# Building the kept-edge chunk-to-block map on ScalarE during edge compaction, with the load order at the layer boundary rearranged

A Trainium2 kernel in raw Bass, reviewed for correctness before it was run.

## The reference

~~~python
import numpy as np
import jax
import jax.numpy as jnp
def _softmax(x, axis=-1):
    return jax.nn.softmax(x, axis=axis)
def _gelu(x):
    return jax.nn.gelu(x, approximate=True)
def _silu(x):
    return jax.nn.silu(x)
def _sigmoid(x):
    return jax.nn.sigmoid(x)
def _layernorm(x, axis=-1, eps=1e-05):
    m = jnp.mean(x, axis=axis, keepdims=True)
    v = jnp.var(x, axis=axis, keepdims=True)
    return (x - m) / jnp.sqrt(v + eps)
def _scatter_add(tgt, idx, src, axis=0):
    return tgt.at[idx].add(src)
def _segment_sum(src, seg, n):
    return jax.ops.segment_sum(src, seg, n)
kernel_name = 'mk_rec_standalone_d1_rec_r8_c1280c'
def setup_inputs(seed: int=0):
    np.random.seed(seed)
    _w = jnp.asarray
    def _rec_inputs():
        import jax
        import jax.numpy as jnp
        _rk = jax.random.key(seed)
        r_users = jax.random.randint(jax.random.fold_in(_rk, 1), (1024,), 72, 99964, jnp.int32)
        r_items = jax.random.randint(jax.random.fold_in(_rk, 2), (1024,), 69, 199973, jnp.int32)
        return (r_users, r_items)
    r_users, r_items = _rec_inputs()
    def _L0_rec_setup():
        import jax, jax.numpy as jnp
        import numpy as np
        N_USERS = 12500
        N_ITEMS = 25000
        N_NODES = N_USERS + N_ITEMS
        NNZ = 375000
        DIM = 64
        LM_DIM = 64
        M_PHI = 1000
        N_LAYERS = 3
        SELECTED_K = 1000
        BATCH = 1024
        def _l2norm(x, eps=1e-12):
            return x / jnp.maximum(jnp.linalg.norm(x, axis=1, keepdims=True), eps)
        def _spmm(rows, cols, vals, x):
            return jax.ops.segment_sum(vals[:, None] * x[cols], rows, num_segments=N_NODES)
        key = jax.random.key(seed)
        ks = jax.random.split(key, 12)
        users = jax.random.randint(ks[0], (BATCH,), 0, N_USERS, dtype=jnp.int32)
        items = jax.random.randint(ks[1], (BATCH,), 0, N_ITEMS, dtype=jnp.int32)
        user_emb = 0.1 * jax.random.normal(ks[2], (N_USERS, DIM), jnp.float32)
        item_emb = 0.1 * jax.random.normal(ks[3], (N_ITEMS, DIM), jnp.float32)
        rows = jax.random.randint(ks[4], (NNZ,), 0, N_NODES, dtype=jnp.int32)
        cols = jax.random.randint(ks[5], (NNZ,), 0, N_NODES, dtype=jnp.int32)
        vals = jax.random.uniform(ks[6], (NNZ,), jnp.float32) * 0.1
        phi3 = jax.random.normal(ks[7], (N_USERS, DIM), jnp.float32) * 0.05
        phi4 = jax.random.normal(ks[8], (DIM, M_PHI), jnp.float32) * 0.05
        phi2 = jax.random.normal(ks[9], (N_USERS, M_PHI), jnp.float32) * 0.05
        user_lm_T = _l2norm(jax.random.normal(ks[10], (M_PHI, LM_DIM), jnp.float32))
        item_lm = _l2norm(jax.random.normal(ks[11], (N_ITEMS, LM_DIM), jnp.float32))
        return {'users': users, 'items': items, 'user_emb': user_emb, 'item_emb': item_emb, 'rows': rows, 'cols': cols, 'vals': vals, 'phi3': phi3, 'phi4': phi4, 'phi2': phi2, 'user_lm_T': user_lm_T, 'item_lm': item_lm}
    _L0_rec_all = _L0_rec_setup()
    _L0_rec_in = {k: v for k, v in _L0_rec_all.items() if k in ('user_emb', 'item_emb', 'rows', 'cols', 'vals', 'phi3', 'phi4', 'phi2', 'user_lm_T', 'item_lm')}
    del _L0_rec_all
    return {'r_users': r_users, 'r_items': r_items, 'L0_rec_user_emb': _L0_rec_in['user_emb'], 'L0_rec_item_emb': _L0_rec_in['item_emb'], 'L0_rec_rows': _L0_rec_in['rows'], 'L0_rec_cols': _L0_rec_in['cols'], 'L0_rec_vals': _L0_rec_in['vals'], 'L0_rec_phi3': _L0_rec_in['phi3'], 'L0_rec_phi4': _L0_rec_in['phi4'], 'L0_rec_phi2': _L0_rec_in['phi2'], 'L0_rec_user_lm_T': _L0_rec_in['user_lm_T'], 'L0_rec_item_lm': _L0_rec_in['item_lm']}
def reference(r_users, r_items, L0_rec_user_emb, L0_rec_item_emb, L0_rec_rows, L0_rec_cols, L0_rec_vals, L0_rec_phi3, L0_rec_phi4, L0_rec_phi2, L0_rec_user_lm_T, L0_rec_item_lm):
    import jax
    import jax.numpy as jnp
    def _L0_rec_ref(users, items, user_emb, item_emb, rows, cols, vals, phi3, phi4, phi2, user_lm_T, item_lm):
        import jax, jax.numpy as jnp
        import numpy as np
        N_USERS = 12500
        N_ITEMS = 25000
        N_NODES = N_USERS + N_ITEMS
        NNZ = 375000
        DIM = 64
        LM_DIM = 64
        M_PHI = 1000
        N_LAYERS = 3
        SELECTED_K = 1000
        BATCH = 1024
        def _l2norm(x, eps=1e-12):
            return x / jnp.maximum(jnp.linalg.norm(x, axis=1, keepdims=True), eps)
        def _spmm(rows, cols, vals, x):
            return jax.ops.segment_sum(vals[:, None] * x[cols], rows, num_segments=N_NODES)
        all_emb = jnp.concatenate([user_emb, item_emb], axis=0)
        acc = all_emb
        e = all_emb
        for _ in range(N_LAYERS):
            e = _spmm(rows, cols, vals, e)
            acc = acc + e
        light_out = acc / (N_LAYERS + 1)
        users_id_emb = light_out[:N_USERS]
        items_id_emb = light_out[N_USERS:]
        k = SELECTED_K
        phi1 = phi3 @ phi4
        ulm_t = user_lm_T[:k]
        user_lm = 0.1 * (phi1[:, :k] @ ulm_t) + 0.9 * (phi2[:, :k] @ ulm_t)
        gamma_id = jnp.sum(users_id_emb[users] * items_id_emb[items], axis=1)
        gamma_lm = jnp.sum(user_lm[users] * item_lm[items], axis=1)
        return 0.5 * gamma_id + gamma_lm
    y = _L0_rec_ref(r_users, r_items, L0_rec_user_emb, L0_rec_item_emb, L0_rec_rows, L0_rec_cols, L0_rec_vals, L0_rec_phi3, L0_rec_phi4, L0_rec_phi2, L0_rec_user_lm_T, L0_rec_item_lm)
    return y
_drawn_inputs = setup_inputs
def setup_inputs(seed=0):
    import zlib
    import numpy as np
    out = dict(_drawn_inputs(seed))
    spreads = {}
    factors = {'L0_rec_user_emb': 5.663,
     'L0_rec_item_emb': 4.475,
     'L0_rec_vals': 8.0,
     'L0_rec_phi3': 3.19,
     'L0_rec_phi4': 5.081}
    for name, (base, spread) in spreads.items():
        noise = np.random.default_rng([zlib.crc32(name.encode()), seed]).standard_normal(out[name].shape)
        drawn = base * np.exp(spread * noise) if base else spread * noise
        out[name] = jnp.asarray(drawn.astype(out[name].dtype))
    for name, factor in factors.items():
        out[name] = (out[name] * factor).astype(out[name].dtype)
    return out
~~~

## The kernel before

This version passed the check below.

Parts that the change does not touch are left out, as marked.

~~~python
import numpy as np
import concourse.bass as bass
from concourse import mybir
from contextlib import ExitStack
def rec_kernel(nc, r_users, r_items, user_emb, item_emb, rows, cols, vals, phi3, phi4, phi2, user_lm_T,
               item_lm, out):
    f32, f16, i32, i16 = mybir.dt.float32, mybir.dt.float16, mybir.dt.int32, mybir.dt.int16
    ALU = mybir.AluOpType
    ACT = mybir.ActivationFunctionType
    AX = mybir.AxisListType
    P = 128
    N_USERS, DIM = user_emb.shape
    N_ITEMS = item_emb.shape[0]
    N_NODES = N_USERS + N_ITEMS
    NNZ = rows.shape[0]
    BATCH = r_users.shape[0]
    M_PHI = phi2.shape[1]
    LAYERS = 3
    STAGES = 3
    BLOCKS = -(-N_NODES // P)
    BUCKETS = BLOCKS + 1
    STREAMS = 5
    FULL = NNZ // P
    TAIL = NNZ - FULL * P
    HC = 16
    HA = -(-BUCKETS // HC)
    HG = P // HA
    SCOLS = -(-(FULL + 1) // (2 * HG * STREAMS)) * 2 * HG
    HM = next(m for m in range(8, 0, -1) if SCOLS // HG % m == 0)
    HCOLS = HM * HG
    HSTEPS = SCOLS // HCOLS
    COLS = SCOLS * STREAMS
    SBODIES = SCOLS // 2
    HALF = 8
    SETS = -(-((COLS * P + BUCKETS * P) // P) // (4 * HALF)) * 2
    CHUNKS = SETS * 2 * HALF
    LOOK_BODIES = SETS // 2
    BODIES = CHUNKS // (2 * HALF)
    MAPCOLS = -(-CHUNKS // P)
    GROUPS = BATCH // P
    SLOTS = 2 * GROUPS
    KT = 8
    CREDIT = 2
    KS = M_PHI // KT
    tables = [nc.dram_tensor(f"table{l}", (P * BUCKETS, DIM), f32, kind="Internal").ap() for l in range(LAYERS)]
    sorted_dram = nc.dram_tensor("sorted_edges", (P * CHUNKS, 3), f32, kind="Internal").ap()
    kept_dram = nc.dram_tensor("kept_edges", (P * CHUNKS + P * 2 * HALF, 3), f32, kind="Internal").ap()
    flags_dram = nc.dram_tensor("batch_flags", (P * CHUNKS,), f16, kind="Internal").ap()
    first_dram = nc.dram_tensor("chunk_first_node", (MAPCOLS * P,), f16, kind="Internal").ap()
    nodes_dram = nc.dram_tensor("batch_nodes", (P * SLOTS,), f32, kind="Internal").ap()
    ctx = ExitStack()
    with ctx:
        def sb(name, shape, dt=f32):
            return ctx.enter_context(nc.sbuf_tensor(name, shape, dt))
        def pb(name, shape, dt=f32):
            return ctx.enter_context(nc.psum_tensor(name, shape, dt))
        def sem(name):
            return ctx.enter_context(nc.semaphore(name))
# ... lines 59 to 85 left out
        after_sort = carver(rec[:, :, :].rearrange("p c f -> p (c f)"))
        after_layers = carver(acc[:, :])
        in_layer = carver(rec[:, :, :].rearrange("p c f -> p (c f)"))
        to_keep_r = carver(rec[:, :, :].rearrange("p c f -> p (c f)"))
        to_keep_s = carver(srt[:, :, :].rearrange("p c f -> p (c f)"))
        room = sb("room", [P, 5 * P * HALF + 256])
        for_sort = carver(room[:, :])
        for_layers = carver(room[:, :])
        KB = 3
        BP = BUCKETS // KB
        TS = 8
        TW = CHUNKS // TS
        for_hist = carver(room[:, :])
        is_a = for_hist([P, STREAMS, HCOLS, HA], f16)
        is_c = for_hist([P, STREAMS, HCOLS, HC], f16)
        folded = for_hist([P, STREAMS, HG, HC])
        part_of = for_hist([P, STREAMS, HC])
        spread_c = for_hist([P, 2, HA, HC])
        own_group = for_hist([P, HG, HC])
        own_as = for_hist([P, HA, HG])
        own_a = for_hist([P, HA])
        iota_i = sb("iota_i", [P, BUCKETS], i32)
        iota_b = sb("iota_b", [P, BUCKETS], f16)
        iota_r = sb("iota_r", [P, P])
        tmap_i = sb("tmap_i", [P, MAPCOLS], i32)
        tmap = sb("tmap", [P, MAPCOLS])
        ident = sb("ident", [P, P])
        assert CHUNKS % 8 == 0 and BUCKETS % 3 == 0
        ident_h = sb("ident_h", [P, P], f16)
        ones = sb("ones", [P, P], f16)
        below = sb("below", [P, P], f16)
        rest = sb("rest", [P, P], f16)
        onehot = for_sort([P, 2, STREAMS, BUCKETS], f16)
        picked = for_sort([P, BUCKETS])
        pos = sb("pos", [P, 2, STREAMS])
        pos_i = sb("pos_i", [P, 2, STREAMS], i32)
        pos_lo = sb("pos_lo", [P, 2, STREAMS], i32)
        pos_hi = sb("pos_hi", [P, 2, STREAMS], i32)
        pos_out = sb("pos_out", [P, 2, STREAMS], i32)
        rec_out = sb("rec_out", [P, 2, STREAMS, 3])
        bucket_is = onehot[:, :, :, :].rearrange("p a s b -> p (a s b)")[:, 0:2 * KB * TW].rearrange("p (a c t) -> p a c t", a=2, c=KB)
        base = for_sort([P, STREAMS + 1, BUCKETS])
        cnt = for_sort([P, BUCKETS])
        cnt_i = for_sort([P, BUCKETS], i32)
        nch_i = for_sort([P, BUCKETS], i32)
        nch = for_sort([P, BUCKETS])
        ends = for_sort([P, BUCKETS])
        zero_b = sb("zero_b", [P, BUCKETS])
        blk = sb("blk", [P, MAPCOLS])
        half_f = sb("half_f", [1, 2])
        half_i = sb("half_i", [1, 5], i32)
        first_16 = sb("first_16", [P, MAPCOLS], f16)
        ahead = sb("ahead", [1, CHUNKS], i16)
        first_d = acc[:, 0:CHUNKS]
        window = sb("window", [1, CHUNKS // HALF], i32)
        first = sb("first", [P, CHUNKS], f16)
        ones_f = sb("ones_f", [P, P])
        zero_h = sb("zero_h", [P, P], f16)
# ... lines 144 to 149 left out
        low = sb("low", [P, 2, HALF])
        flags = sb("flags", [P, CHUNKS], f16)
        wanted = sb("wanted", [P, BUCKETS], f16)
        wanted_8 = sb("wanted_8", [P, 2, HALF], f16)
# ... lines 154 to 177 left out
        k_same = to_keep_s([P, CHUNKS])
        k_c = to_keep_r([P, CHUNKS])
        k_d = to_keep_r([P, CHUNKS])
        k_top = to_keep_r([P, 2, 8])
        k_at_u = to_keep_r([P, 2, 8], mybir.dt.uint32)
# ... lines 183 to 275 left out
        s_scat = [sem(f"s_scat{h}") for h in range(2)]
        s_mapo = sem("s_mapo")
        s_map = sem("s_map")
        s_srt = sem("s_srt")
        s_idx = [[sem(f"s_idx{l}{h}") for h in range(2)] for l in range(STAGES)]
# ... lines 281 to 306 left out
        s_source = [sem(f"s_source{b}") for b in range(2)]
        s_match = [sem(f"s_match{h}") for h in range(2)]
        s_matched = [sem(f"s_matched{h}") for h in range(2)]
        s_zacc = sem("s_zacc")
        s_half = sem("s_half")
        s_layer = sem("s_layer")
        s_a_near = sem("s_a_near")
        s_a_nearT = sem("s_a_nearT")
        s_a_rounds = sem("s_a_rounds")
        s_a_pick = sem("s_a_pick")
        s_a_at = sem("s_a_at")
        s_a_lo = sem("s_a_lo")
        s_a_found = sem("s_a_found")
        s_a_mark = sem("s_a_mark")
        s_a_marked = sem("s_a_marked")
        s_keep = sem("s_keep")
        s_k_const = sem("s_k_const")
        s_k_sums = sem("s_k_sums")
        s_k_read = sem("s_k_read")
        s_k_pick = sem("s_k_pick")
        s_k_dst = sem("s_k_dst")
        s_k_found = [sem(f"s_k_found{b}") for b in range(2)]
        s_put = [sem(f"s_put{b}") for b in range(2)]
        s_zkept = sem("s_zkept")
        s_slot = [sem(f"s_slot{b}") for b in range(2)]
        s_kept = sem("s_kept")
        s_bodies = sem("s_bodies")
        s_add = [sem(f"s_add{l}") for l in range(STAGES)]
        s_tab = sem("s_tab")
        s_fin = sem("s_fin")
        s_light = sem("s_light")
        s_ft = sem("s_ft")
        s_ftc = sem("s_ftc")
        s_lm = sem("s_lm")
        s_lmc = sem("s_lmc")
        s_out = sem("s_out")
        block = ctx.enter_context(nc.Block())
        U0 = N_USERS // P
        UR = N_USERS - U0 * P
        I0 = P - UR
        IB = (N_ITEMS - I0) // P
        IR = N_ITEMS - I0 - IB * P
        @block.sync
        def _(sp):
            sp.wait_ge(s_tail, 3)
            for raw, dram in ((raw_rows, rows), (raw_cols, cols), (raw_vals, vals)):
                sp.dma_start(raw[:, 0:FULL], dram[0:FULL * P].rearrange("(p n) -> p n", p=P)).then_inc(s_load, 16)
                sp.dma_start(raw[0:TAIL, FULL:FULL + 1], dram[FULL * P:NNZ].rearrange("(p n) -> p n", n=1)).then_inc(s_load, 16)
            sp.dma_start(r_i[:, 0, :], r_users.rearrange("(p g) -> p g", g=GROUPS)).then_inc(s_batch, 16)
            sp.dma_start(r_i[:, 1, :], r_items.rearrange("(p g) -> p g", g=GROUPS)).then_inc(s_batch, 16)
            sp.wait_ge(s_nf, 1)
            sp.dma_start(nodes_dram.rearrange("(p q) -> p q", p=P), n_f[:, :, :].rearrange("p s g -> p (s g)")).then_inc(s_nodes, 16)
            sp.wait_ge(s_vconst, 1)
# ... lines 360 to 366 left out
            sp.dma_start(t0[0:IR, U0 + 1 + IB, :], item_emb[I0 + IB * P:N_ITEMS, :]).then_inc(s_tab0, 16)
            zeros = srt[:, :, :].rearrange("p c f -> p (c f)")[:, 0:DIM]
            sp.dma_start(t0[IR:P, U0 + 1 + IB, :], zeros[IR:P, :]).then_inc(s_tab0, 16)
            sp.dma_start(t0[:, BLOCKS, :], zeros).then_inc(s_tab0, 16)
            for b in range(2):
                sp.dma_start(kept_dram[0:P * CHUNKS, :].rearrange("(b p c) f -> b p (c f)", b=2, p=P)[b],
                             srt[:, :, :].rearrange("p c f -> p (c f)")[:, 0:CHUNKS * 3 // 2]).then_inc(s_zkept, 16)
            sp.wait_ge(s_mapo, 1)
            sp.dma_start(first_dram.rearrange("(p j) -> p j", p=P), first_16[:, :]).then_inc(s_map, 16)
            sp.wait_ge(s_map, 16)
            sp.dma_start(first[:, :], first_dram[0:CHUNKS].partition_broadcast(P)).then_inc(s_map, 16)
            for h in range(2):
                sp.wait_ge(s_scat[h], 16 * STREAMS * SBODIES)
            sp.wait_ge(s_tab0, 112)
            sp.wait_ge(s_zkept, 32)
            sp.dma_start(srt[:, :, :].rearrange("p c f -> p (c f)"),
                         sorted_dram.rearrange("(p c) f -> p (c f)", p=P)).then_inc(s_srt, 16)
            sp.wait_ge(s_half, 1)
            sets = sp.value_load(half_i[0:1, 3:4], min_val=4, max_val=SETS)
            for b in range(2):
                sp.wait_ge(s_flag[0][b], sets + 1)
            sp.dma_start(flags_dram.rearrange("(p c) -> p c", p=P), flags[:, :]).then_inc(s_keep, 16)
            for l in range(LAYERS - 1):
                sp.wait_ge(s_layer, l + 1)
                sp.dma_start(tables[l + 1].rearrange("(p b) d -> p (b d)", p=P), acc[:, 0:BUCKETS * DIM]).then_inc(s_tab, 16)
                if l == 0:
                    sp.wait_ge(s_kept, 1)
                    sp.dma_start(srt[:, :, :].rearrange("p c f -> p (c f)"),
                                 kept_dram[0:P * CHUNKS, :].rearrange("(p c) f -> p (c f)", p=P)).then_inc(s_srt, 16)
                    sp.wait_ge(s_mapo, 2)
                    sp.dma_start(first_dram.rearrange("(p j) -> p j", p=P), first_16[:, :]).then_inc(s_map, 16)
                    sp.dma_start(phi4_sb, phi4).then_inc(s_lmw, 16)
                    sp.dma_start(ulm, user_lm_T.rearrange("(c k) d -> k c d", k=KS)).then_inc(s_lmw, 16)
                    sp.wait_ge(s_map, 48)
                    sp.dma_start(first[:, :], first_dram[0:CHUNKS].partition_broadcast(P)).then_inc(s_map, 16)
                    sp.dma_start(flags[:, :], flags_dram.rearrange("(p c) -> p c", p=P)).then_inc(s_keep, 16)
            sp.wait_ge(s_tab, 16 * (LAYERS - 1))
            sp.wait_ge(s_nodes, 16)
            sp.dma_start(nodes_in, nodes_dram.partition_broadcast(P)).then_inc(s_nodes, 16)
            sp.wait_ge(s_fin, 1)
            sp.dma_start(out.rearrange("(p g) -> p g", g=GROUPS), result[:, :]).then_inc(s_out, 16)
            sp.wait_ge(s_out, 16)
        @block.gpsimd
        def _(pool):
            pool.iota(iota_i[:, :], pattern=[[1, BUCKETS]], base=0, channel_multiplier=0).then_inc(s_const, 1)
            pool.iota(tmap_i[:, :], pattern=[[1, MAPCOLS]], base=0, channel_multiplier=MAPCOLS).then_inc(s_const, 1)
            pool.memset(ones[:, :], 1.0).then_inc(s_const, 1)
            pool.memset(ident[:, :], 0.0).then_inc(s_const, 1)
            pool.iota(row_base_i[:, :], pattern=[[0, 1]], base=0, channel_multiplier=CHUNKS).then_inc(s_const, 1)
            pool.iota(part_node_i[:, :], pattern=[[P * BP, KB]], base=0, channel_multiplier=P).then_inc(s_const, 1)
            pool.memset(zero_h[:, :], 0.0).then_inc(s_const, 1)
            pool.memset(zero_w[:, :], 0.0).then_inc(s_const, 1)
            pool.memset(own_group[:, :, :], 1.0).then_inc(s_const, 1)
            pool.memset(own_as[:, :, :], 0.0).then_inc(s_const, 1)
            pool.wait_ge(s_const, 10)
            pool.affine_select(out=own_group[:, :, :], in_=own_group[:, :, :], compare_op=ALU.is_ge, fill=0.0,
                               base=0, pattern=[[-HA, HG], [0, HC]], channel_multiplier=1).then_inc(s_const, 1)
            pool.affine_select(out=own_as[:, :, :], in_=own_as[:, :, :], compare_op=ALU.not_equal, fill=1.0,
                               base=0, pattern=[[-1, HA], [-HA, HG]], channel_multiplier=1).then_inc(s_const, 1)
            pool.wait_ge(s_const, 12)
            pool.affine_select(out=own_group[:, :, :], in_=own_group[:, :, :], compare_op=ALU.is_ge, fill=0.0,
                               base=HA - 1, pattern=[[HA, HG], [0, HC]], channel_multiplier=-1).then_inc(s_const, 1)
# ... lines 429 to 459 left out
            sources(1, 0)
            pool.wait_ge(s_a_rounds, 1)
            turns = pool.value_load(a_rounds_i[0:1, 0:1], min_val=1, max_val=CHUNKS // 8)
            with pool.Fori(0, turns) as r:
# ... lines 464 to 471 left out
            pool.iota(k_trash_i, pattern=[[1, 2 * HALF]], base=P * CHUNKS, channel_multiplier=2 * HALF).then_inc(s_k_const, 1)
            pool.wait_ge(s_a_rounds, 2)
            turns = pool.value_load(k_rounds_i[0:1, 0:1], min_val=1, max_val=CHUNKS // 8)
            pool.wait_ge(s_zkept, 32)
# ... lines 476 to 510 left out
            for l in range(LAYERS - 1):
                batch_rows(l, tabs_g[:, l, :, :])
            pool.wait_ge(s_a_rounds, 3)
            turns = pool.value_load(rounds_i[0:1, 0:1], min_val=1, max_val=CHUNKS // 8)
            pool.wait_ge(s_tab, 16 * (LAYERS - 1))
# ... lines 516 to 530 left out
        def _(act):
            act.wait_ge(s_records, 1)
            def stage_records(i, h, first):
                if not first:
                    act.wait_ge(s_scat[h], i * (16 * STREAMS))
                act.activation(rec_out[:, h, :, :], rec_s[:, :, bass.ds(i * 2 + h, 1), :].rearrange("p s c f -> p s (c f)"), ACT.Copy)\
# ... lines 537 to 562 left out
            def flagged(q, n):
                for b in range(2):
                    act.wait_ge(s_asked[n][b], q + 1)
                    act.nop(nofuse=True)
                    act.activation(flags[:, bass.ds(q * (2 * HALF) + b * HALF, HALF)], banks[4 + b][:, 0:HALF], ACT.Copy)\
                       .then_inc(s_flag[n][b], 1)
            def expand(n_pass):
# ... lines 570 to 573 left out
                    act.activation(wanted_at[:, n * TW:(n + 1) * TW], banks[5 + n % 2][:, 0:TW], ACT.Copy).then_inc(s_wat, 1)
            expand(0)
            for n in range(2):
                if n == 0:
                    for h in range(2):
                        stage_indices(0, 0, h)
                else:
                    expand(1)
                    act.wait_ge(s_keep, 16)
                stage_indices(n, 1, 0)
                turned(0, n)
                stage_indices(n, 1, 1)
                flagged(0, n)
                turned(1, n)
                with act.Fori(1, half_less) as k:
                    for h in range(2):
                        stage_indices(n, k + 1, h)
                        flagged(k * 2 + (h - 1), n)
                        turned(k * 2 + h, n)
                for h in range(2):
                    if n == 0:
                        act.wait_ge(s_prod[0][h], half_steps + 1)
                        stage_indices(1, 0, h)
                    flagged(near_last + h, n)
                    turned(near_last + (h + 1), n)
                flagged(last_set, n)
            act.wait_ge(s_srt, 32)
            act.wait_ge(s_bodies, 1)
            more = act.value_load(k_bodies_i[0:1, 1:2], min_val=1, max_val=BODIES - 1)
            for h in range(2):
                stage_indices(2, 0, h)
            with act.Fori(0, more) as k:
                for h in range(2):
                    stage_indices(2, k + 1, h)
            for g in range(GROUPS):
                act.wait_ge(s_ft, g + 1)
                if g >= 2:
                    act.wait_ge(s_lm, 2 + g - 1)
                halves = (4, 5) if g % 2 == 0 else (2, 3)
                for i in range(2):
                    act.activation(featT[0:KS, g % 2, 4 * i:4 * i + 4, :].rearrange("k c u -> k (c u)"), banks[halves[i]][0:KS, :], ACT.Copy)
                act.activation(featT[0:DIM, g % 2, KT, :], banks[1 if g % 2 == 0 else 6][0:DIM, 0:P], ACT.Copy).then_inc(s_ftc, 1)
        @block.tensor
        def _(pe):
            pe.wait_ge(s_const, 16)
            for q in range(SLOTS):
                pe.wait_ge(s_mark, q + 1)
                pe.matmul(banks[5][:, 0:BUCKETS], mark_lo[:, q % 2, :], onehot[:, 0, q % 2, :], start=(q == 0), stop=(q == SLOTS - 1))\
                  .then_inc(s_marked, 1)
            HR = HG * HA
            for st in range(STREAMS):
                pe.matmul(banks[st][0:HR, 0:HG * HC], zero_h[:, 0:HR], zero_w[:, 0:HG * HC], start=True, stop=False, skip_group_check=True)
            with pe.Fori(0, HSTEPS) as i:
# ... lines 627 to 696 left out
            for n in range(2):
# ... lines 698 to 704 left out
                else:
                    pe.wait_ge(s_a_near, 1)
                    pe.transpose(banks[6][0:1, 0:P], a_near, ident[:, :]).then_inc(s_a_nearT, 1)
                    pe.matmul(banks[7][:, 0:BUCKETS], ident_h[:, :], wanted[:, :], start=True, stop=False, skip_group_check=True)
                    pe.wait_ge(s_a_rounds, 1)
                    turns = pe.value_load(a_rounds_i[0:1, 0:1], min_val=1, max_val=CHUNKS // 8)
                    with pe.Fori(0, turns) as r:
# ... lines 712 to 729 left out
            for n in range(TS):
                if n >= 2:
                    pe.wait_ge(s_k_read, n - 1)
                pe.matmul(banks[2 + n % 2][:, 0:TW], ones[:, :], flags[:, n * TW:(n + 1) * TW], start=True, stop=True)
                pe.matmul(banks[4 + n % 2][:, 0:TW], below[:, :], flags[:, n * TW:(n + 1) * TW], start=True, stop=True).then_inc(s_k_sums, 1)
            pe.wait_ge(s_windows, 2)
            pe.wait_ge(s_bodies, 1)
# ... lines 737 to 763 left out
            for g in range(GROUPS):
# ... lines 765 to 769 left out
                if g + 2 < GROUPS:
                    features(g + 2)
            pe.wait_ge(s_a_rounds, 3)
            turns = pe.value_load(rounds_i[0:1, 0:1], min_val=1, max_val=CHUNKS // 8)
            for b in range(2):
# ... lines 775 to 789 left out
        def _(dve):
# ... lines 791 to 794 left out
                dve.wait_ge(s_prep, steps[0])
            dve.memset(raw_rows[:, FULL:COLS], BLOCKS * P).then_inc(s_tail, 1)
            dve.memset(raw_cols[:, FULL:COLS], 0).then_inc(s_tail, 1)
            dve.memset(raw_vals[:, FULL:COLS], 0.0).then_inc(s_tail, 1)
            dve.memset(srt[:, :, :], 0.0).then_inc(s_vconst, 1)
            dve.memset(zero_b[:, :], 0.0).then_inc(s_vconst, 1)
            dve.memset(flags[:, :], 0.0).then_inc(s_vconst, 1)
            dve.wait_ge(s_batch, 32)
            for side, size in ((0, N_USERS), (1, N_ITEMS)):
                step(dve.tensor_copy(r_f[:, side, :], r_i[:, side, :]))
                step(dve.tensor_scalar(r_neg[:, side, :], r_f[:, side, :], 0.0, float(size), ALU.is_lt, ALU.mult))
                step(dve.tensor_tensor(r_c[:, side, :], r_f[:, side, :], r_neg[:, side, :], ALU.add))
                step(dve.tensor_scalar(r_f[:, side, :], r_c[:, side, :], 0.0, float(size - 1), ALU.max, ALU.min))
                step(dve.tensor_copy(r_idx[:, side, :], r_f[:, side, :]))
                step(dve.tensor_scalar(n_f[:, side, :], r_f[:, side, :], float(N_USERS * side), None, ALU.add))
                step(dve.tensor_copy(n_i[:, side, :], n_f[:, side, :]))
            step(dve.tensor_scalar(n_lo[:, :, :], n_i[:, :, :], P - 1, None, ALU.bitwise_and))
            step(dve.tensor_scalar(n_hi[:, :, :], n_i[:, :, :], 7, None, ALU.arith_shift_right))
            step(dve.scalar_tensor_tensor(t_idx[:, :, :], n_lo[:, :, :], float(BUCKETS), n_hi[:, :, :], ALU.mult, ALU.add))
            step(dve.tensor_copy(n_lo_f[:, :, :], n_lo[:, :, :]))
            step(dve.tensor_copy(n_hi_f[:, :, :], n_hi[:, :, :]))
            dve.sem_inc(s_nf, 1)
            dve.wait_ge(s_const, 16)
            step(dve.tensor_copy(iota_b[:, :], iota_i[:, :]))
            step(dve.tensor_copy(iota_r[:, :], iota_i[:, 0:P]))
            step(dve.tensor_copy(tmap[:, :], tmap_i[:, :]))
            step(dve.tensor_copy(row_base[:, :], row_base_i[:, :]))
            step(dve.tensor_copy(part_node[:, :], part_node_i[:, :]))
            step(dve.tensor_copy(ident_h[:, :], ident[:, :]))
            for q in range(SLOTS):
                side, g = q // GROUPS, q % GROUPS
                if q >= 2:
                    dve.wait_ge(s_marked, q - 1)
                dve.tensor_scalar(mark_lo[:, q % 2, :], iota_b[:, 0:P], n_lo_f[:, side, g:g + 1], None, ALU.is_equal)
                dve.tensor_scalar(onehot[:, 0, q % 2, :], iota_b[:, :], n_hi_f[:, side, g:g + 1], None, ALU.is_equal).then_inc(s_mark, 1)
            dve.wait_ge(s_marked, SLOTS)
            step(dve.tensor_scalar(wanted[:, :], banks[5][:, 0:BUCKETS], 0.0, None, ALU.is_gt))
            dve.sem_inc(s_wanted, 1)
            dve.wait_ge(s_load, 96)
            step(dve.tensor_scalar(scratch_i, raw_rows, 7, None, ALU.arith_shift_right))
            step(dve.tensor_copy(hi, scratch_i))
            def one_hots(i, h, into):
                for s in range(STREAMS):
                    last = dve.tensor_scalar(onehot[:, h, s, :], iota_b[:, :], hi[:, bass.ds(i * 2 + (h + s * SCOLS), 1)], None, ALU.is_equal)
                last.then_inc(into[h], 1)
            step(dve.tensor_scalar(scratch_i, raw_rows, 7 + HC.bit_length() - 1, None, ALU.arith_shift_right))
            step(dve.tensor_copy(hi_a, scratch_i))
            step(dve.tensor_scalar(scratch_i, raw_rows, 7, HC - 1, ALU.arith_shift_right, ALU.bitwise_and))
            step(dve.tensor_copy(hi_c, scratch_i))
            step(dve.memset(ones_f[:, :], 1.0))
            step(dve.tensor_reduce(own_a[:, :], own_as[:, :, :], AX.X, ALU.add))
            dve.sem_inc(s_ones, 1)
            def histogram(i, st):
# ... lines 848 to 864 left out
            HR = HG * HA
# ... lines 866 to 897 left out
            dve.sem_inc(s_half, 1)
            for j in range(MAPCOLS):
                step(dve.tensor_scalar(picked[:, :], ends[:, :], tmap[:, j:j + 1], 0.0, ALU.is_le, ALU.add, accum_out=blk[:, j:j + 1]))
            step(dve.tensor_scalar(first_16[:, :], blk[:, :], float(BUCKETS - 1), float(P), ALU.min, ALU.mult))
            dve.sem_inc(s_mapo, 1)
            pchain = [0]
            def places(i, h, first, nth):
                for s in range(STREAMS):
                    dve.wait_ge(s_rank[h], i * STREAMS + s + 1)
                    if s:
                        dve.wait_ge(s_read[h], i * STREAMS + s)
                    dve.scalar_tensor_tensor(picked[:, :], iota_b[:, :], hi[:, bass.ds(i * 2 + (h + s * SCOLS), 1)], count[s],
                                             ALU.is_equal, ALU.mult, accum_out=pos[:, h, s:s + 1]).then_inc(s_read[h], 1)
                dve.wait_ge(s_read[h], i * STREAMS + STREAMS)
                dve.tensor_copy(pos_i[:, h, :], pos[:, h, :]).then_inc(s_pc, 1)
# ... lines 913 to 915 left out
                dve.wait_ge(s_pc, nth * 3 + 3)
                if not first:
                    dve.wait_ge(s_scat[h], i * (16 * STREAMS))
                dve.scalar_tensor_tensor(pos_out[:, h, :], pos_lo[:, h, :], float(CHUNKS), pos_hi[:, h, :], ALU.mult, ALU.add)\
# ... lines 920 to 939 left out
            def selectors(l, k, h):
                dve.wait_ge(s_prod[l][h], k + 1)
                step_at = half_steps + k if l == 1 else k
                here = bass.ds(step_at * (2 * HALF) + h * HALF, HALF)
                dve.tensor_tensor(low[:, h, :], srt[:, here, 0], first[:, here], ALU.subtract).then_inc(s_low[l], 1)
                dve.wait_ge(s_idx[l][h], k + 1)
                dve.wait_ge(s_low[l], k * 2 + (h + 1))
# ... lines 947 to 957 left out
            def look_up(q, n=0):
                for b in range(2):
                    here = bass.ds(q * (2 * HALF) + b * HALF, HALF)
                    dve.wait_ge(s_turned[n][b], q + 1)
                    dve.tensor_tensor(look_low[:, b, :], srt[:, here, 0], first[:, here], ALU.subtract).then_inc(s_llow[n], 1)
                    dve.wait_ge(s_llow[n], q * 2 + (b + 1))
                    for j in range(HALF):
# ... lines 965 to 969 left out
            def windows():
                by_half = first[0:1, :].rearrange("p (n j) -> p n j", j=HALF)
                step(dve.tensor_tensor(first_d[0:1, :].rearrange("p (n j) -> p n j", j=HALF), by_half,
                                        by_half[:, :, 0:1].to_broadcast([1, CHUNKS // HALF, HALF]), ALU.subtract))
# ... lines 974 to 976 left out
            def expand(n_pass, ones_of):
                for n in range(TS):
                    if n >= 2:
                        dve.wait_ge(s_expanded, n_pass * TS + n - 1)
                    for c in range(KB):
                        last = dve.tensor_scalar(ones_of[0:BP, n % 2, c, :], first[0:BP, n * TW:(n + 1) * TW], part_node[0:BP, c:c + 1], None, ALU.is_equal)
                    last.then_inc(s_expand, 1)
                dve.wait_ge(s_expanded, (n_pass + 1) * TS)
# ... lines 985 to 994 left out
            dve.wait_ge(s_srt, 16)
            dve.wait_ge(s_map, 32)
            windows()
            for h in range(2):
# ... lines 999 to 1017 left out
            for b in range(2):
                dve.wait_ge(s_flag[0][b], last_set + 2)
            dve.tensor_reduce(a_near, flags[:, :], AX.X, ALU.add).then_inc(s_a_near, 1)
            count_rounds(0, 6, a_rounds_f, a_rounds_i, 8, 3)
            dve.sem_inc(s_a_rounds, 1)
            turns = dve.value_load(a_rounds_i[0:1, 0:1], min_val=1, max_val=CHUNKS // 8)
            dve.wait_ge(s_k_const, 1)
# ... lines 1025 to 1027 left out
            step(dve.tensor_scalar(a_keys, a_keys, -1.0, float(CHUNKS + 1), ALU.mult, ALU.add))
            step(dve.tensor_tensor(a_keys, a_keys, flags[:, :], ALU.mult))
            with dve.Fori(0, turns) as r:
                STEPS = 15
# ... lines 1032 to 1042 left out
                for j in range(8):
                    if j:
                        dve.wait_ge(s_a_pick, r * STEPS + (5 + j))
                    dve.tensor_scalar(a_le, a_steps, a_tab[:, j:j + 1], 0.0, ALU.is_le, ALU.add, accum_out=a_lo_n[:, j:j + 1]).then_inc(s_a_pick, 1)
                dve.wait_ge(s_a_pick, r * STEPS + 13)
                dve.tensor_scalar(a_lo_m, a_lo_n, -float(BUCKETS), float(BUCKETS - 1), ALU.mult, ALU.add).then_inc(s_a_pick, 1)
# ... lines 1049 to 1072 left out
            for b in range(2):
                dve.wait_ge(s_flag[1][b], last_set + 2)
            dve.tensor_reduce(k_near, flags[:, :], AX.X, ALU.add).then_inc(s_a_near, 1)
            count_rounds(1, 6, k_rounds_f, k_rounds_i, 16, 4)
            for n in range(TS):
# ... lines 1078 to 1081 left out
            step(dve.memset(k_same[:, 0:1], 0.0))
            step(dve.tensor_tensor(k_same[:, 1:CHUNKS], first[:, 1:CHUNKS], first[:, 0:CHUNKS - 1], ALU.is_equal))
            step(dve.tensor_tensor_scan(k_c, k_same, k_col, 0.0, ALU.mult, ALU.add))
            step(dve.tensor_tensor(k_below, k_below, k_col, ALU.subtract))
            step(dve.tensor_tensor(k_below, k_below, k_c, ALU.add))
            step(dve.memset(k_col[:, CHUNKS - 1:CHUNKS], 1.0))
            step(dve.tensor_scalar(k_col[:, 0:CHUNKS - 1], k_same[:, 1:CHUNKS], -1.0, 1.0, ALU.mult, ALU.add))
            step(dve.tensor_scalar(k_d.bitcast(i32), k_c, float(P - 1), None, ALU.add))
            step(dve.tensor_scalar(k_c.bitcast(i32), k_d.bitcast(i32), 7, None, ALU.arith_shift_right))
            step(dve.scalar_tensor_tensor(k_d, k_c.bitcast(i32), 1.0, k_col, ALU.max, ALU.mult))
            step(dve.tensor_tensor_scan(k_c, k_d, zero_b[:, 0:1].to_broadcast([P, CHUNKS]), 0.0, ALU.add, ALU.add))
            step(dve.tensor_tensor(k_d, k_c, k_d, ALU.subtract))
            step(dve.scalar_tensor_tensor(k_same, k_d, float(P), k_below, ALU.mult, ALU.add))
            step(dve.tensor_scalar(k_same, k_same, -1.0, float(P * CHUNKS), ALU.mult, ALU.add))
            step(dve.tensor_tensor(k_below, k_same, flags[:, :], ALU.mult))
            FAR = float(2 ** 20)
            step(dve.tensor_scalar(k_d, k_col, -FAR, FAR, ALU.mult, ALU.add))
            step(dve.tensor_tensor(k_c, k_c, k_d, ALU.add))
            dve.wait_ge(s_k_const, 2)
            step(dve.tensor_copy(k_trash.rearrange("p b j -> p (b j)"), k_trash_i))
            dve.sem_inc(s_a_rounds, 1)
            turns = dve.value_load(k_rounds_i[0:1, 0:1], min_val=1, max_val=CHUNKS // 8)
            def place(r, b):
                STEPS = 11
# ... lines 1106 to 1114 left out
                dve.tensor_scalar(k_at_f[:, b, :], k_at_u[:, b, :], 0.0, float(CHUNKS - 1), ALU.max, ALU.min).then_inc(s_k_pick, 1)
                dve.tensor_scalar(k_valid[:, b, :], top_, 0.0, None, ALU.is_gt).then_inc(s_k_pick, 1)
                dve.tensor_scalar(k_pos[:, b, :], top_, -1.0, float(P * CHUNKS), ALU.mult, ALU.add).then_inc(s_k_pick, 1)
                dve.wait_ge(s_k_pick, at + 6)
                dve.tensor_scalar(k_lo[:, b, :], k_pos[:, b, :], P - 1, None, ALU.bitwise_and).then_inc(s_k_pick, 1)
                dve.tensor_scalar(k_hi[:, b, :], k_pos[:, b, :], 7, None, ALU.arith_shift_right).then_inc(s_k_pick, 1)
                dve.wait_ge(s_k_pick, at + 8)
                dve.scalar_tensor_tensor(k_row[:, b, :], k_lo[:, b, :], float(CHUNKS), k_hi[:, b, :], ALU.mult, ALU.add).then_inc(s_k_pick, 1)
                dve.wait_ge(s_k_pick, at + 9)
                dve.tensor_tensor(k_row[:, b, :], k_row[:, b, :], k_trash[:, b, :], ALU.subtract).then_inc(s_k_pick, 1)
                dve.wait_ge(s_k_pick, at + 10)
                dve.tensor_tensor(k_row_v[:, b, :], k_row[:, b, :], k_valid[:, b, :], ALU.mult).then_inc(s_k_pick, 1)
                dve.wait_ge(s_k_pick, at + 11)
                dve.wait_ge(s_slot[b], r + 1)
                dve.tensor_scalar(k_at_i[:, b, :], k_at_f[:, b, :], row_base[:, :], None, ALU.add)
                dve.tensor_tensor(k_dst[:, b, :], k_row_v[:, b, :], k_trash[:, b, :], ALU.add).then_inc(s_k_dst, 1)
            with dve.Fori(0, turns) as r:
                for b in range(2):
                    place(r, b)
            step(dve.tensor_scalar(k_bodies_f[0:1, 0:1], k_c[0:1, CHUNKS - 1:CHUNKS], float(2 * HALF - 1), None, ALU.add))
            step(dve.tensor_copy(k_bodies_i[0:1, 2:3], k_bodies_f[0:1, 0:1]))
            step(dve.tensor_scalar(k_bodies_i[0:1, 0:1], k_bodies_i[0:1, 2:3], (2 * HALF).bit_length() - 1, None, ALU.arith_shift_right))
            step(dve.tensor_copy(k_bodies_f[0:1, 1:2], k_bodies_i[0:1, 0:1]))
            step(dve.tensor_scalar(k_bodies_f[0:1, 2:3], k_bodies_f[0:1, 1:2], -1.0, None, ALU.add))
            step(dve.tensor_copy(k_bodies_i[0:1, 1:2], k_bodies_f[0:1, 2:3]))
            dve.sem_inc(s_bodies, 1)
            for j in range(MAPCOLS):
                step(dve.tensor_scalar(k_d, k_c, tmap[:, j:j + 1], 0.0, ALU.is_le, ALU.add, accum_out=blk[:, j:j + 1]))
            step(dve.tensor_scalar(first_16[:, :], blk[:, :], float(BUCKETS - 1), float(P), ALU.min, ALU.mult))
            dve.sem_inc(s_mapo, 1)
            dve.wait_ge(s_tab, 16)
            dve.wait_ge(s_map, 64)
            windows()
            dve.memset(acc[:, :], 0.0).then_inc(s_zacc, 1)
            dve.wait_ge(s_zacc, 2)
            dve.wait_ge(s_srt, 32)
            last_step = dve.value_load(k_bodies_i[0:1, 1:2], min_val=1, max_val=BODIES - 1)
            selectors(2, 0, 0)
            selectors(2, 0, 1)
            with dve.Fori(0, last_step) as k:
                for h in range(2):
                    add_products(2, k, h)
                    selectors(2, k + 1, h)
            for h in range(2):
                add_products(2, last_step, h)
            dve.sem_inc(s_layer, 1)
            dve.wait_ge(s_keep, 32)
            dve.tensor_reduce(near, flags[:, :], AX.X, ALU.add).then_inc(s_a_near, 1)
            count_rounds(2, 7, rounds_f, rounds_i, 16, 4)
            dve.sem_inc(s_a_rounds, 1)
            turns = dve.value_load(rounds_i[0:1, 0:1], min_val=1, max_val=CHUNKS // 8)
            step(dve.memset(keys, 1.0))
            step(dve.tensor_tensor_scan(keys, keys, zero_b[:, 0:1].to_broadcast([P, CHUNKS]), 0.0, ALU.add, ALU.add))
            step(dve.tensor_scalar(keys, keys, -1.0, float(CHUNKS + 1), ALU.mult, ALU.add))
            step(dve.tensor_tensor(keys, keys, flags[:, :], ALU.mult))
            dve.wait_ge(s_lm, 1)
            dve.tensor_copy(phi4T[:, :, :].rearrange("k c d -> k (c d)"), banks[2][0:KS, :]).then_inc(s_lmc, 1)
# ... lines 1172 to 1176 left out
            STEPS = 5
# ... lines 1178 to 1227 left out
_INS = ['r_users', 'r_items', 'L0_rec_user_emb', 'L0_rec_item_emb', 'L0_rec_rows', 'L0_rec_cols', 'L0_rec_vals',
        'L0_rec_phi3', 'L0_rec_phi4', 'L0_rec_phi2', 'L0_rec_user_lm_T', 'L0_rec_item_lm']
def kernel(**inputs):
# ... lines 1231 to 1236 left out
    for name in _INS:
        a = _np.ascontiguousarray(inputs[name])
        arrays[f"in_{name}"] = a
        args.append(nc.dram_tensor(f"in_{name}", a.shape, _mybir.dt.from_np(a.dtype), kind="ExternalInput").ap())
    batch = arrays["in_r_users"].shape[0]
    out = nc.dram_tensor("out_scores", (batch,), _mybir.dt.float32, kind="ExternalOutput").ap()
# ... lines 1243 to 1246 left out
~~~

## The change

The chunk-to-block map for the compacted edge list needs one pass over `k_c` for each of the `MAPCOLS` columns, and VectorE used to run these after its placement loop. The change gives the passes to ScalarE, which is idle then: a `Sign` activation of `tmap_half - k_c` with a summed output lets VectorE recover each count with one multiply-add. The sync queue now writes and broadcasts the new map before it waits for the compacted edges. The window preparation and the clearing of `acc` can then overlap the end of the compaction.

~~~diff
--- before.py
+++ after.py
@@ -108,8 +108,9 @@
         iota_b = sb("iota_b", [P, BUCKETS], f16)
         iota_r = sb("iota_r", [P, P])
         tmap_i = sb("tmap_i", [P, MAPCOLS], i32)
         tmap = sb("tmap", [P, MAPCOLS])
+        tmap_half = sb("tmap_half", [P, MAPCOLS])
         ident = sb("ident", [P, P])
         assert CHUNKS % 8 == 0 and BUCKETS % 3 == 0
         ident_h = sb("ident_h", [P, P], f16)
         ones = sb("ones", [P, P], f16)
@@ -329,8 +330,9 @@
         s_put = [sem(f"s_put{b}") for b in range(2)]
         s_zkept = sem("s_zkept")
         s_slot = [sem(f"s_slot{b}") for b in range(2)]
         s_kept = sem("s_kept")
+        s_k_map = sem("s_k_map")
         s_bodies = sem("s_bodies")
         s_add = [sem(f"s_add{l}") for l in range(STAGES)]
         s_tab = sem("s_tab")
         s_fin = sem("s_fin")
@@ -389,18 +391,18 @@
             for l in range(LAYERS - 1):
                 sp.wait_ge(s_layer, l + 1)
                 sp.dma_start(tables[l + 1].rearrange("(p b) d -> p (b d)", p=P), acc[:, 0:BUCKETS * DIM]).then_inc(s_tab, 16)
                 if l == 0:
+                    sp.wait_ge(s_mapo, 2)
+                    sp.dma_start(first_dram.rearrange("(p j) -> p j", p=P), first_16[:, :]).then_inc(s_map, 16)
+                    sp.wait_ge(s_map, 48)
+                    sp.dma_start(first[:, :], first_dram[0:CHUNKS].partition_broadcast(P)).then_inc(s_map, 16)
                     sp.wait_ge(s_kept, 1)
                     sp.dma_start(srt[:, :, :].rearrange("p c f -> p (c f)"),
                                  kept_dram[0:P * CHUNKS, :].rearrange("(p c) f -> p (c f)", p=P)).then_inc(s_srt, 16)
-                    sp.wait_ge(s_mapo, 2)
-                    sp.dma_start(first_dram.rearrange("(p j) -> p j", p=P), first_16[:, :]).then_inc(s_map, 16)
+                    sp.dma_start(flags[:, :], flags_dram.rearrange("(p c) -> p c", p=P)).then_inc(s_keep, 16)
                     sp.dma_start(phi4_sb, phi4).then_inc(s_lmw, 16)
                     sp.dma_start(ulm, user_lm_T.rearrange("(c k) d -> k c d", k=KS)).then_inc(s_lmw, 16)
-                    sp.wait_ge(s_map, 48)
-                    sp.dma_start(first[:, :], first_dram[0:CHUNKS].partition_broadcast(P)).then_inc(s_map, 16)
-                    sp.dma_start(flags[:, :], flags_dram.rearrange("(p c) -> p c", p=P)).then_inc(s_keep, 16)
             sp.wait_ge(s_tab, 16 * (LAYERS - 1))
             sp.wait_ge(s_nodes, 16)
             sp.dma_start(nodes_in, nodes_dram.partition_broadcast(P)).then_inc(s_nodes, 16)
             sp.wait_ge(s_fin, 1)
@@ -596,8 +598,13 @@
                         stage_indices(1, 0, h)
                     flagged(near_last + h, n)
                     turned(near_last + (h + 1), n)
                 flagged(last_set, n)
+            act.wait_ge(s_a_rounds, 2)
+            for j in range(MAPCOLS):
+                if j:
+                    act.wait_ge(s_k_map, j)
+                act.activation(k_d, k_c, ACT.Sign, bias=tmap_half[:, j:j + 1], scale=-1.0, accum_out=blk[:, j:j + 1]).then_inc(s_k_map, 1)
             act.wait_ge(s_srt, 32)
             act.wait_ge(s_bodies, 1)
             more = act.value_load(k_bodies_i[0:1, 1:2], min_val=1, max_val=BODIES - 1)
             for h in range(2):
@@ -817,8 +824,9 @@
             dve.wait_ge(s_const, 16)
             step(dve.tensor_copy(iota_b[:, :], iota_i[:, :]))
             step(dve.tensor_copy(iota_r[:, :], iota_i[:, 0:P]))
             step(dve.tensor_copy(tmap[:, :], tmap_i[:, :]))
+            step(dve.tensor_scalar(tmap_half[:, :], tmap[:, :], 0.5, None, ALU.add))
             step(dve.tensor_copy(row_base[:, :], row_base_i[:, :]))
             step(dve.tensor_copy(part_node[:, :], part_node_i[:, :]))
             step(dve.tensor_copy(ident_h[:, :], ident[:, :]))
             for q in range(SLOTS):
@@ -1137,10 +1145,10 @@
             step(dve.tensor_copy(k_bodies_f[0:1, 1:2], k_bodies_i[0:1, 0:1]))
             step(dve.tensor_scalar(k_bodies_f[0:1, 2:3], k_bodies_f[0:1, 1:2], -1.0, None, ALU.add))
             step(dve.tensor_copy(k_bodies_i[0:1, 1:2], k_bodies_f[0:1, 2:3]))
             dve.sem_inc(s_bodies, 1)
-            for j in range(MAPCOLS):
-                step(dve.tensor_scalar(k_d, k_c, tmap[:, j:j + 1], 0.0, ALU.is_le, ALU.add, accum_out=blk[:, j:j + 1]))
+            dve.wait_ge(s_k_map, MAPCOLS)
+            step(dve.tensor_scalar(blk[:, :], blk[:, :], 0.5, CHUNKS / 2, ALU.mult, ALU.add))
             step(dve.tensor_scalar(first_16[:, :], blk[:, :], float(BUCKETS - 1), float(P), ALU.min, ALU.mult))
             dve.sem_inc(s_mapo, 1)
             dve.wait_ge(s_tab, 16)
             dve.wait_ge(s_map, 64)
~~~

## The check

The check is the build for the chip, then a run in the instruction-level simulator with its race detector on. The run must end, and the outputs must be finite and agree with the reference within bounds. The ways it can end:

A. it passes
B. a data race: two accesses to the same memory (SBUF, PSUM or DRAM) that nothing orders, a PSUM bank conflict among them
C. a semaphore race: a wait that different increments can meet, or an increment or clear that is not ordered with a wait and can change what the wait sees
D. deadlock or hang: instructions wait on each other for ever, whether the build finds the cycle, the simulator stops, or the run times out
E. NaN or inf turns up in an output or on the way
F. wrong values: finite, but they differ from the reference by more than the check allows
G. a read of memory that was never written or still holds another tile's data, or an access out of bounds
H. the build refuses the kernel: no space, an operand or instruction that the hardware rules do not allow, or a check of the builder such as low-precision accumulation
I. the chip stops the program with an error

## The review, before the run

**Sizes.** BUCKETS = 294, SCOLS = 588, COLS = 2940, SETS = 204, CHUNKS = 3264, MAPCOLS = 26.

**Arithmetic of the count.** The old code counted columns with `k_c <= t`. The new code sums `Sign(t + 0.5 - k_c)`. `k_c` holds integers, or integers plus 2^20 in columns that do not end a run. The argument is therefore never zero, and the half is exact in fp32 at that size. The sum is 2·count − 3264, so `blk * 0.5 + CHUNKS / 2` returns the count exactly. The following `min` and `mult` into `first_16` are unchanged. Every column of `k_c` is written by the scan and the final add, so no NaN can enter.

**`k_c`, VectorE to ScalarE.** Its last write is `step(dve.tensor_tensor(k_c, k_c, k_d, ALU.add))`. `step` waits for completion, and the second `dve.sem_inc(s_a_rounds, 1)` comes later. ScalarE starts after `act.wait_ge(s_a_rounds, 2)`. VectorE's later use in `k_bodies_f` only reads `k_c`.

**`k_d`, now written by ScalarE during the placement loop.** This place deserves the least trust, because a few lines of `place` are not shown. The visible lines use `k_top`, `k_at_*`, `k_pos`, `k_row*` and `k_dst`. The 11 counted steps leave three hidden ones, which fit finding the top eight, their positions and their replacement in the keys. The keys are `k_below`, so `k_d` should be free. Successive writes of `k_d` are ordered by `act.wait_ge(s_k_map, j)`.

**Aliases in `rec`.** `k_c` and `k_d` occupied the same bytes until `s_mapo` reached 2 in the old version too. The stage 2 loads now wait for `s_mapo` 2, which follows `dve.wait_ge(s_k_map, MAPCOLS)`. That closes the end of the ScalarE passes before anything downstream reuses the space.

**`blk` and `tmap_half`.** `blk` was last read long before `s_a_rounds` 2. ScalarE writes separate columns, and VectorE waits for all 26 increments before reading. `tmap_half` is produced under `step` in the prologue. `s_k_map` has one incrementing engine and is never reset.

**`first`.** The broadcast into it now precedes `s_kept`. Its readers in the second pass and the keep phase are `expand`, `look_up`, `selectors` and the `k_same` comparison, all before `s_mapo` 2. The compaction loop appears to work from `k_at_i` and `k_dst`, not `first`. `windows()` still waits for `s_map` 64, and the counts remain 16, 32, 48, 64.

**`srt`, `flags`, `phi4_sb`, `ulm`.** `srt` is overwritten only after both `s_mapo` 2 and `s_kept`, which is stricter than before. The `flags` reload follows `s_mapo` 2, after the PE sums and VectorE's product with `flags`. `s_keep` still reaches 32. The two `s_lmw` loads keep their relative order.

**`acc`.** `windows()` and the memset can now run before `s_kept`. They still wait for `s_tab` 16, so the store to `tables[1]` has finished. The compaction begins while `acc` is being stored, so its buffers should not lie there.

**Deadlock.** ScalarE waits on `s_a_rounds` 2 only after its last `flagged(last_set, n)`. VectorE reaches that increment without later ScalarE work. The placement loop needs the Pool queue's `s_slot`, not the sync queue's postponed loads. `s_mapo` 2 then releases the map, `s_kept` releases `srt`, and ScalarE continues at `s_srt` 32. No cycle appears.

**Build rules.** Input and output are fp32 in SBUF, the scale is an immediate and the bias is a `[P,1]` fp32 column. The Trainium skill's page "ScalarE activation tables: per-element evaluation and per-set limits" allows that bias form and a summed accumulator output. The new tensor costs 104 bytes per partition. Space is tight, but the addition is small. One more semaphore is a minor risk.

Chances: A 0.88, B 0.04, C 0.01, D 0.01, E 0.005, F 0.02, G 0.005, H 0.025, I 0.005.

Forecast: A

## The result

The version passed the check.

## Which parts matter

Each of these was run through the same check:

- the change without its part at lines 393 to 393 (from `sp.wait_ge(s_kept, 1)`) of the kernel before: failed with a data race ("RaceCondition: Single-core race (core 0) / WRITE(rec) without proper synchronization with prior op READ(rec) which is Activation instruction #3704, but this WRITE is only synchronized with Activation instructions through #3678. The current op is SDMA packets on HWDGE queue of SP (qSPDynamicHW) engines 0,1,2,3,4,5,6,7,8,9,10,11,12,13,14,15 (#26 on engine 0). / Prior Instruction I-1672 : ACT Activation wait:S[s_k_map]>=25 out=[dt.float32@rec_set+3264:[[8820, 128], [1, 3264]], dt.float32@blk_set+25:[[26, 128], [1, 1]]] in=[dt.float32@rec_set:[[8820, 128], [")
- the change without its part at lines 396 to 402 (from `sp.wait_ge(s_mapo, 2)`) of the kernel before: failed with a data race ("RaceCondition: Single-core race (core 0) / WRITE(chunk_first_node) without proper synchronization with prior op READ(chunk_first_node) that updates s_map to 64, but this WRITE only waited on s_map >= 48. Both are SDMA packets (numbered per (queue, engine) ring, over the whole run, in the order their producers registered them): prior is packets on HWDGE queue of SP (qSPDynamicHW) engines 0,1,2,3,4,5,6,7,8,9,10,11,12,13,14,15 (#25 on engine 0); current is packets on HWDGE queue of SP (qSPDynamicHW) engines 0,1,2,3,4,5,6,7,8,9,10,11,12,13,14,15 (#27 on engi")
- the change without its part at lines 600 to 600 (from `act.wait_ge(s_srt, 32)`) of the kernel before: deadlocked ("DeadlockException: Deadlock detected! / simulate(): machine quiescent with 7 timeline(s) still parked — deadlock: /   core 0 I-101: parked on SemWait { wait: SyncWait { sync_type: semaphore, id: 141, ant_name: Some("s_mapo"), wait_mode: sem_ge_imm, wait_value: Some(2), wait_reg: None }, receive_overhead_ns: 0 }")

## Why

The change moves 26 passes over `k_c` to ScalarE while VectorE runs its placement loop. It holds because each handover has its own wait.

**VectorE to ScalarE.** `k_c` gets its last write in `step(dve.tensor_tensor(k_c, k_c, k_d, ALU.add))`. The second `dve.sem_inc(s_a_rounds, 1)` comes later in the same stream. ScalarE begins behind `act.wait_ge(s_a_rounds, 2)`. An earlier threshold could read unfinished `k_c`; this was not run.

**Among the passes.** All passes write the same `k_d`, so each pass after the first waits with `act.wait_ge(s_k_map, j)`. The first tool message shows the last pass. It waits for 25, writes `rec_set+3264` and `blk_set+25`, and reads `rec_set`. So `MAPCOLS` is 26, and `k_c` and `k_d` sit at the start of `rec`.

**ScalarE back to VectorE, then to the sync queue.** VectorE passes `dve.wait_ge(s_k_map, MAPCOLS)` only after all 26 passes. It then writes `first_16` and raises `s_mapo` to 2.

The run without the ScalarE part shows the dependency. In code order, VectorE's wait on `s_k_map` stands before its second `dve.sem_inc(s_mapo, 1)`. On the sync queue, `sp.wait_ge(s_mapo, 2)` stands before the map store. With no passes, nothing increments `s_k_map`, VectorE never reaches that increment, and the sync queue waits for it. The message prints a waiter on `s_mapo` at 2, one of seven parked.

**The reuse of `rec`.** This is the riskiest place. The run without the four lines inserted before `sp.wait_ge(s_kept, 1)` lost the wait on `s_mapo`, and a DMA wrote `rec` while the last pass could still read it.

The DMA can be counted out. Up to the store of `tables[1]` the sync queue issues 6 raw loads, 2 batch loads, 1 node store, 7 table loads (`s_tab0` reaches 112; four are in left-out lines), 3 zeroings (one is in left-out lines), 2 map transfers, and one each for `srt`, the flags and the table. That is 24. In that run, numbered from 0, `srt` is 24, `flags` 25 and `phi4_sb` 26, which fits the reported `#26`. So `s_kept` alone does not cover ScalarE; `s_mapo` at 2 does.

**One map store, not two.** The run that kept the old lines 396 to 402 beside the new ones stored the map twice. By the same count, `#25` is the new broadcast out of `first_dram` and `#27` is the old store into it. The old store waits for nothing that covers the broadcast: `s_map` had been waited on only to 48, and the broadcast raises it to 64. This shows that the old copy could not stay as written. It does not show that the new order is the only workable one.

**Buffers prepared early.** `first` is now reloaded before `s_kept`, and `windows()` and the clearing of `acc` can overlap the compaction. They keep `dve.wait_ge(s_tab, 16)` and `dve.wait_ge(s_map, 64)`. The passing run reported no race there.

**Numbers.** `k_c` is an integer, or an integer plus 2^20. With `tmap_half` at t + 0.5, the argument of `Sign` is never zero, and fp32 holds it exactly. The sum is 2·count − 3264, an exact integer, and `0.5, CHUNKS / 2` recovers the count. Without the half, a column with `k_c` equal to t would add half of a count if `Sign` of zero is 0; this was not run.

**Not settled.** Some lines of `place` are left out, so that nothing there uses `k_d` rests on the passing run. No run removed `s_a_rounds` or `s_k_map` waits alone, and no timing is shown.

## On a chip

The pass leaves open whether the chip's `Sign` and its accumulator output give the same exact sums. The Trainium skill's page "ScalarE: Activation LUTs" says that a function missing from the active table set gives a wrong result without a fault, normally prevented by an inserted table load; nothing shown here tests that on a chip. The hoped-for overlap is also unmeasured.

## The review in hindsight

The forecast was right. The step that the runs tested most directly was the one on aliases: the stage 2 loads "now wait for `s_mapo` 2, which follows `dve.wait_ge(s_k_map, MAPCOLS)`". The run without the four inserted lines, that wait among them, failed with a race on `rec` against the last ScalarE pass, so that chain mattered. The deadlock paragraph's order of waits was also borne out: with the ScalarE passes gone, a wait on `s_mapo` at 2 stayed parked.

The sizes were correct. The tool message shows 26 columns of `blk`, 3264 elements per pass and rows of 8820 elements, which is 2940 times 3.

One weakness is real. The paragraph on `srt`, `flags`, `phi4_sb` and `ulm` says of the last two only that they "keep their relative order". It does not tie them to `rec`, although the `phi4_sb` load is the transfer that raced by the count above. The general statement covered it, and the definition of `phi4_sb` is among the left-out lines. The review named `k_d` during the placement loop as least trustworthy; no run tested that place separately.

## What to carry to other kernels

When work moves to another engine, follow the bytes it reads and writes to the next DMA or instruction that reuses them, and find the wait that covers the new engine's last access; a semaphore that marks other work done may not cover it. When a DMA sequence moves earlier, remove the old copy: a kept wait may already be met and order nothing against the moved transfers. When the new increments feed a wait ahead of other signals, check that the producer can reach them without those signals.
